# A change to a kernel

A Trainium2 kernel in raw Bass. Each change is traced through the code before it is run; then its result is given, and at the end why.

## The inputs

From the reference program:

~~~python
kernel_name = 'mk_conv_preact_d2_conv_nchw48_2c24cf'
~~~

The reference program's inputs, by name, type and shape:

~~~text
x: float32 [2, 48, 512, 512]
L0_conv_qkv_w: float32 [144, 48, 1, 1]
L0_conv_dw_w: float32 [144, 1, 3, 3]
L0_conv_proj_w: float32 [48, 48, 1, 1]
L0_conv_temperature: float32 [8, 1, 1]
L1_conv_down_w: float32 [48, 48, 5]
L1_conv_down_b: float32 [48]
L1_conv_right_w: float32 [48, 48, 5]
L1_conv_right_b: float32 [48]
L1_conv_left_w: float32 [48, 48, 5]
L1_conv_left_b: float32 [48]
~~~

## The kernel

This version passes the check below. Parts that the changes do not touch are left out, as marked.

~~~python
from contextlib import ExitStack
import concourse.bass as bass
from concourse import mybir
F32 = mybir.dt.float32
F32R = mybir.dt.float32r
ALU = mybir.AluOpType
ACT = mybir.ActivationFunctionType
AX = mybir.AxisListType
B, C, H, W = 2, 48, 512, 512
HEADS = 8
HC = C // HEADS
N = 4
TOK = W // N
HD = HC * N * N
ODD = 64
PP = ODD + C
T = 16
G = H // T
NP = T // 2
NQ = NP + 1
NB = T // N
W2 = W // 2
# ... lines 23 to 27 left out
def flat(ap):
    return ap.rearrange("p a b -> p (a b)")
def program(nc, x, wqkv, dwqkv, projT, temp, down_w, down_b, right_w, right_b, left_w, left_b,
            gstat, gsel, g112, ident, out):
    def dram(name, shape):
# ... lines 33 to 39 stand in the diff
    l_cols = dram("l_cols", (G, PP, B, H // 2, T))
    with ExitStack() as whole:
        def sem(name):
            return whole.enter_context(nc.semaphore(name))
        def keep(name, shape, dt=F32):
# ... lines 45 to 53 left out
        attT = keep("attT", [HD, B, HEADS, HD])
        x1_stats = keep("x1_stats", [PP, B, G * NP, 6])
        gn1_scale = keep("gn1_scale", [PP, B])
        gn1_bias = keep("gn1_bias", [PP, B])
        g112_sb = keep("g112_sb", [PP, PP])
        eye = keep("eye", [TOK, TOK])
        setup_and_stats(nc, sem, x, wqkv, dwqkv, gstat, gsel, g112, ident, w_high, w_low, g112_sb, eye,
                        gn0_scale, gn0_bias, top_scale, top_bias, end_scale, end_bias)
# ... lines 62 to 68 stand in the diff
        scan(nc, sem, steps_sems, "down", down_w, down_b, x1_scan, d_rows, gn1_scale, gn1_bias)
# ... lines 70 to 76 stand in the diff
    link(nc.vector.tensor_tensor(out, out, root, ALU.add))
    link(nc.vector.tensor_scalar(out, out, 0.5, None, ALU.mult))
    link(nc.vector.reciprocal(out, out))
def setup_and_stats(nc, sem, x, wqkv, dwqkv, gstat, gsel, g112, ident, w_high, w_low, g112_sb, eye,
                    gn0_scale, gn0_bias, top_scale, top_bias, end_scale, end_bias):
    CH, FM = 8192, 512
    BC = 128
    NCH = B * C * H * W // BC // CH
    PER = CH // FM
    xv = x.rearrange("b c h w -> (b c h w)").rearrange("(p n f) -> p n f", p=BC, f=CH)
    with ExitStack() as ctx:
        def sb(name, shape):
            return ctx.enter_context(nc.sbuf_tensor(name, shape, F32))
# ... lines 90 to 102 left out
        cleared, params = sem("cleared"), sem("params")
        chunk = [sem("chunk0"), sem("chunk1")]
        chunk_used = [sem("chunk_used0"), sem("chunk_used1")]
        dv_step = sem("setup_dve")
        mean_ready, group_mean, mv_ready, group_mv = sem("mean_ready"), sem("group_mean"), sem("mv_ready"), sem("group_mv")
        var_ready, root_ready = sem("var_ready"), sem("root_ready")
        NPARAM = 4 + 2 + 6
        with nc.Block() as block:
            @block.sync
            def _(sp):
                sp.dma_start(xs[:, 0], xv[:, 0]).then_inc(chunk[0], 16)
                sp.dma_start(xs[:, 1], xv[:, 1]).then_inc(chunk[1], 16)
                sp.dma_start(gstat_sb[:], gstat).then_inc(params, 16)
                sp.dma_start(gsel_sb[:], gsel).then_inc(params, 16)
                sp.dma_start(g112_sb[:], g112).then_inc(params, 16)
                sp.dma_start(eye[:], ident).then_inc(params, 16)
                sp.wait_ge(cleared, 1)
                for r in range(2):
                    half = slice(ODD * r, ODD * r + C)
                    sp.dma_start(w1[half, :], wqkv).then_inc(params, 16)
                for cfg, r, ty in ((0, 0, 0), (0, 1, 1), (1, 0, 2), (2, 1, 0), (3, 0, 1), (3, 1, 2)):
                    half = slice(ODD * r, ODD * r + C)
                    sp.dma_start(dw[half, cfg], dwqkv[ty].unsqueeze(0).broadcast_to([C, 3, 3 * C])).then_inc(params, 16)
                with sp.Fori(1, NCH // 2) as i:
                    for s in range(2):
                        sp.wait_ge(chunk_used[s], i)
                        sp.dma_start(xs[:, s], xv[:, bass.ds(2 * i + s, 1)]).then_inc(chunk[s], 16)
            @block.vector
            def _(v):
                nc.vector.memset(w1[:], 0.0)
                nc.vector.memset(dw[:], 0.0).then_inc(cleared, 1)
                with v.Fori(0, NCH // 2) as i:
                    for s in range(2):
                        v.wait_ge(chunk[s], 16 * i + 16)
                        for j in range(PER):
                            last = nc.vector.bn_stats(stats[:, bass.ds((2 * i + s) * PER + j, 1), :],
# ... lines 139 to 141 left out
                def link(ins):
                    n[0] += 1
                    ins.then_inc(dv_step, 1)
# ... lines 145 to 151 left out
                nc.vector.tensor_tensor(mv[:, 1:2], mv[:, 1:2], diff[:], ALU.add).then_inc(mv_ready, 1)
                v.wait_ge(group_mv, 1)
                sel = ps_sel[:, 0:2 * B].rearrange("p (b two) -> p b two", two=2)
                nc.vector.tensor_scalar(var[:], sel[:, :, 1], GN_EPS, None, ALU.add).then_inc(var_ready, 1)
# ... lines 156 to 164 left out
                for cfg in range(CFG):
                    for tx in range(3):
                        ins = nc.vector.tensor_tensor(dense[:, cfg, tx], dw[:, cfg, tx], w1[:], ALU.mult)
# ... lines 168 to 171 left out
            def _(act):
                act.wait_ge(var_ready, 1)
                nc.scalar.activation(root[:], var[:], ACT.Sqrt).then_inc(root_ready, 1)
            @block.tensor
            def _(pe):
                pe.wait_ge(params, 16 * NPARAM)
                pe.wait_ge(mean_ready, 1)
                nc.tensor.matmul(ps_mean[:, 0:1], gstat_sb[:], diff[:], start=True, stop=True).then_inc(group_mean, 1)
                pe.wait_ge(mv_ready, 1)
                for b in range(B):
                    last = nc.tensor.matmul(ps_sel[:, 2 * b:2 * b + 2], gsel_sb[:, b], mv[:], start=True, stop=True)
                last.then_inc(group_mv, 1)
def load_pairs(eng, x, b, dst, g, landed, top=False, end=False):
    rows = x[b].rearrange("c (m two) w -> two c m w", two=2)
    a = 1 if top else 0
    e = NQ - 1 if end else NQ
    if top or end:
        eng.dma_start(dst[0:C, a:NQ], rows[1, :, NP * g - 1 + a:NP * g - 1 + NQ]).then_inc(landed, 16)
        eng.dma_start(dst[ODD:PP, 0:e], rows[0, :, NP * g:NP * g + e]).then_inc(landed, 16)
    else:
        eng.dma_start(dst[0:C, :], rows[1, :, bass.ds(NP * g - 1, NQ)]).then_inc(landed, 16)
        eng.dma_start(dst[ODD:PP, :], rows[0, :, bass.ds(NP * g, NQ)]).then_inc(landed, 16)
# ... lines 194 to 200 left out
def attention(nc, sem, x, w_high, w_low, norm0, temp, eye, v_blocks, attT):
    HQ = 2 * HEADS
    QKV = 3 * C
    with ExitStack() as ctx:
        def sb(name, shape, dt=F32):
            return ctx.enter_context(nc.sbuf_tensor(name, shape, dt))
# ... lines 207 to 209 left out
        with ExitStack() as inner:
# ... lines 211 to 225 left out
            tiles_clear, zero_ready, sums_clear = sem("tiles_clear"), sem("zero_ready"), sem("sums_clear")
            def per_batch(name):
                return [sem(f"{name}_b{b}") for b in range(B)]
            raw_in = [[sem(f"qk_raw_in_b{b}_{s}") for s in range(2)] for b in range(B)]
# ... lines 230 to 233 left out
            v_stored = [[sem(f"v_stored_b{b}_{s}") for s in range(2)] for b in range(B)]
# ... lines 235 to 240 left out
            with nc.Block() as block:
                @block.gpsimd
                def _(pool):
                    nc.gpsimd.memset(raw[:], 0.0)
                    nc.gpsimd.memset(x_high[:].bitcast(F32), 0.0)
                    nc.gpsimd.memset(x_low[:].bitcast(F32), 0.0).then_inc(tiles_clear, 1)
                @block.sync
                def _(sp):
                    sp.wait_ge(tiles_clear, 1)
                    for b in range(B):
                        for s in range(2):
                            if b:
                                sp.wait_ge(low_ready[b - 1], G - 1 + s)
                            load_pairs(sp, x, b, raw[:, s], s, raw_in[b][s], top=s == 0)
                        with sp.Fori(1, G // 2 - 1) as i:
                            for s in range(2):
                                sp.wait_ge(low_ready[b], 2 * i + s - 1)
                                load_pairs(sp, x, b, raw[:, s], 2 * i + s, raw_in[b][s])
                        for s in range(2):
                            sp.wait_ge(low_ready[b], G - 3 + s)
                            load_pairs(sp, x, b, raw[:, s], G - 2 + s, raw_in[b][s], end=s == 1)
                @block.scalar
                def _(act):
                    def high(b, g, s, q):
                        act.wait_ge(normed[b], NQ * g + q + 1)
                        nc.scalar.copy(x_high[:, s, q, :, 1:TOK + 1],
                                       raw[:, s, q].rearrange("p (j m) -> p m j", m=N)).then_inc(high_ready[b], 1)
                    def v_block(b, n, g, i):
# ... lines 269 to 272 left out
                        nc.scalar.copy(v_out[:, half, :, i % 2, :], vt_ps[:]).then_inc(vt_moved[b], 1)
# ... lines 274 to 278 left out
                    def group(b, g, s, first, last_group=False):
                        for i in range(NB):
                            n = NB * g + i
                            for dy in (0, 2):
                                if not last_group:
                                    slot = 2 * i + dy // 2 - 1
                                    if slot == 0 and not first:
                                        act.wait_ge(conv_done[b], N * NB * g)
# ... lines 287 to 292 left out
                                act.wait_ge(conv_done[b], N * n + dy + 1)
                                move(nc.scalar.copy, i % 2, dy).then_inc(act_moved[b], 1)
# ... lines 295 to 297 left out
                    for b in range(B):
                        if b:
                            act.wait_ge(conv_done[b - 1], N * NB * G)
# ... lines 301 to 317 left out
                def _(pe):
# ... lines 319 to 330 left out
                    def group(b, g, s, first):
                        pe.wait_ge(low_ready[b], g + 1)
                        for i in range(NB):
                            n = NB * g + i
                            for dy in range(N):
                                if not (first and i == 0 and dy < 2):
                                    if dy % 2 == 0:
                                        pe.wait_ge(act_moved[b], 2 * n + dy // 2)
                                    else:
                                        pe.wait_ge(dve_moved[b], 2 * n + dy // 2)
# ... lines 341 to 378 left out
                def _(v):
# ... lines 380 to 383 left out
                    def norm(b, g, s, q):
                        scale, bias = norm_factors(norm0, b, g, q)
                        nc.vector.tensor_scalar(raw[:, s, q], raw[:, s, q], scale, bias, ALU.mult, ALU.add).then_inc(normed[b], 1)
                    def low(b, g, s, q):
                        v.wait_ge(high_ready[b], NQ * g + q + 1)
                        ins = nc.vector.tensor_tensor(x_low[:, s, q, :, 1:TOK + 1],
                                                      raw[:, s, q].rearrange("p (j m) -> p m j", m=N),
                                                      x_high[:, s, q, :, 1:TOK + 1], ALU.subtract)
                        if q == NQ - 1:
                            ins.then_inc(low_ready[b], 1)
                    def group(b, g, s, first, last_group=False):
                        for i in range(NB):
# ... lines 396 to 399 left out
                            for dy in (1, 3):
                                slot = 2 * i + dy // 2
                                if not last_group:
                                    if slot == 0:
                                        v.wait_ge(raw_in[b][1 - s], 32 if first else 16 * (g + 1 - (1 - s)) + 32)
                                    for q in pairs_at(slot):
                                        norm(b, g + 1, 1 - s, q)
                                v.wait_ge(conv_done[b], N * n + dy + 1)
                                move(nc.vector.tensor_copy, i % 2, dy).then_inc(dve_moved[b], 1)
# ... lines 409 to 419 left out
                            nc.vector.tensor_tensor(sums, sums, sq[:], ALU.add).then_inc(squared[b], 1)
# ... lines 421 to 436 left out
        softmax(nc, sem, sumsq, ones, gram_sb, temp, eye, attT)
def softmax(nc, sem, sumsq, ones, gram_sb, temp, eye, attT):
    HQ = 2 * HEADS
    with ExitStack() as ctx:
        def sb(name, shape):
            return ctx.enter_context(nc.sbuf_tensor(name, shape, F32))
# ... lines 443 to 452 left out
        params, norms, scaled = sem("att_params"), sem("norms"), sem("diag_ready")
        spread, negmax, exped, probs = sem("spread"), sem("negmax"), sem("exped"), sem("probs")
        turned, turned_moved, step = sem("turned"), sem("turned_moved"), sem("att_step")
        norm2_ready, norm_ready = sem("norm2_ready"), sem("norm_ready")
        with nc.Block() as block:
            @block.sync
            def _(sp):
                sp.dma_start(temp_sb[:], temp.broadcast_to([HD, HEADS])).then_inc(params, 16)
            @block.vector
            def _(v):
                n = [0]
                def link(ins):
                    n[0] += 1
                    ins.then_inc(step, 1)
                    v.wait_ge(step, n[0])
                v.wait_ge(params, 16)
                for b in range(B):
# ... lines 470 to 473 left out
                    rk = rnorm[:, b].rearrange("p (h two) -> p h two", two=2)[:, :, 1]
                    link(nc.vector.tensor_tensor(rk, rk, temp_sb[:], ALU.mult))
                    for h in range(HEADS):
                        ins = nc.vector.tensor_scalar(diag[:, h], eye[0:HD, 0:HD], rnorm[:, b, 2 * h + 1:2 * h + 2], None, ALU.mult)
                    ins.then_inc(scaled, 1)
                    v.wait_ge(spread, b + 1)
                    for h in range(HEADS):
                        ins = nc.vector.tensor_scalar(att[:, h], gram_sb[:, b, h], rnorm[:, b, 2 * h:2 * h + 1], None, ALU.mult)
                    link(ins)
# ... lines 483 to 488 left out
                    for h in range(HEADS):
                        ins = nc.vector.tensor_scalar(prob[:, h], prob[:, h], total[:, h:h + 1], None, ALU.mult)
                    ins.then_inc(probs, 1)
                    v.wait_ge(turned, b + 1)
                    nc.vector.tensor_copy(attT[:, b].rearrange("p (f h) d -> p f (h d)", f=2),
                                          ps[:, :, 0:4 * HD]).then_inc(turned_moved, 1)
            @block.scalar
            def _(act):
                for b in range(B):
                    act.wait_ge(norm2_ready, b + 1)
                    nc.scalar.activation(norm[:], norm2[:], ACT.Sqrt).then_inc(norm_ready, 1)
                    act.wait_ge(negmax, b + 1)
                    for h in range(HEADS):
                        nc.scalar.activation(prob[:, h], att[:, h], ACT.Exp, bias=top[:, h:h + 1],
                                             accum_out=total[:, h:h + 1]).then_inc(exped, 1)
            @block.tensor
            def _(pe):
                for b in range(B):
                    if b:
                        pe.wait_ge(turned_moved, b)
                    for k in range(HQ):
                        last = nc.tensor.matmul(ps[:, 0, k:k + 1], sumsq[:, b, k], ones[:, 0:1], start=True, stop=True)
                    last.then_inc(norms, 1)
                    pe.wait_ge(scaled, b + 1)
                    for half in range(2):
                        last = nc.tensor.matmul(ps[:, half, 0:4 * HD], ones[0:HD, :],
                                                flat(diag[:, 4 * half:4 * half + 4]), start=True, stop=True)
                    last.then_inc(spread, 1)
                    pe.wait_ge(probs, b + 1)
# ... lines 518 to 524 stand in the diff
        def sb(name, shape):
            return ctx.enter_context(nc.sbuf_tensor(f"{name}_b{b}", shape, F32))
        def s_(name):
            return sem(f"{name}_b{b}")
        res = sb("res", [PP, 2, NP, W])
        v_in = sb("v_in", [HD, 2, HEADS, NB, TOK])
        mixed = sb("mixed", [TOK, 2, N * N, ODD])
# ... lines 532 to 538 stand in the diff
        cleared, proj_in = s_("mix_cleared"), s_("proj_in")
# ... lines 540 to 548 stand in the diff
        with nc.Block() as block:
            @block.sync
            def _(sp):
                def load_v(g, s):
                    sp.dma_start(v_in[:, s].rearrange("p h i n -> p h (i n)"),
                                 v_blocks[b, bass.ds(g, 1)].rearrange("g p h n -> (g p) h n")).then_inc(v_landed[s], 16)
                def load_res(g, s):
                    rows = x[b].rearrange("c (m two) w -> two c m w", two=2)
# ... lines 557 to 565 stand in the diff
                    sp.dma_start(projd[ODD * q:ODD * q + C, ODD * q:ODD * q + C], projT).then_inc(proj_in, 16)
                load_res(0, 0)
                load_v(1, 1)
                load_res(1, 1)
                with sp.Fori(1, G // 2) as i:
                    for s in range(2):
                        sp.wait_ge(att_done, NB * (2 * i + s - 1))
                        load_v(2 * i + s, s)
                        sp.wait_ge(summed, NM * (2 * i + s - 1))
                        load_res(2 * i + s, s)
                        store(2 * i + s - 2, s)
                for s in range(2):
# ... lines 578 to 584 stand in the diff
                    for m in ms:
                        if not (first and m < NBANK):
                            pe.wait_ge(summed, NM * g + m - NBANK + 1)
                        nc.tensor.matmul(o_ps[:, m % NBANK], projd[:], flat(turned[:, s, m]),
                                         start=True, stop=True).then_inc(o_done, 1)
                def turn(n, slot, first):
                    pe.wait_ge(taken, n + 1)
                    if not first:
                        pe.wait_ge(turn_moved, n)
                    for m in range(NM):
                        last = nc.tensor.transpose(t_ps[:, m], flat(mixed[:, slot, 2 * m:2 * m + 2])[:, 0:PP], eye[:])
                    last.then_inc(turn_done, 1)
                def group(g, s, first):
                    pe.wait_ge(v_landed[s], 8 * (g - s) + 16)
                    for i in range(NB):
                        n = NB * g + i
                        if not (first and i == 0):
                            pe.wait_ge(taken, n)
                        for h in range(HEADS):
                            last = nc.tensor.matmul(a_ps[:, h // 4, (h % 4) * HD:(h % 4 + 1) * HD], v_in[:, s, h, i, :],
                                                    attT[:, b, h], start=True, stop=True)
                        last.then_inc(att_done, 1)
                        if i:
                            turn(n - 1, (i - 1) % 2, first and i == 1)
                        if not first:
                            if i == 0:
                                pe.wait_ge(turn_moved, n)
                            project(g - 1, 1 - s, (2 * i, 2 * i + 1), isinstance(g, int))
                    turn(NB * g + NB - 1, (NB - 1) % 2, False)
# ... lines 614 to 616 left out
                with pe.Fori(1, G // 2) as i:
                    group(2 * i, 0, False)
                    group(2 * i + 1, 1, False)
                pe.wait_ge(turn_moved, NB * G)
                project(G - 1, 1, range(NM), False)
            @block.scalar
            def _(act):
# ... lines 624 to 637 stand in the diff
                            act.wait_ge(turn_done, n - 1)
                        act.wait_ge(att_done, n + 1)
                        take(0, i % 2)
                        take(1, i % 2).then_inc(taken, 1)
                        if i:
# ... lines 643 to 670 stand in the diff
                    for dx2 in range(2):
                        m = 2 * dy + dx2
                        v.wait_ge(o_done, NM * g + m + 1)
                        for q in range(2):
                            ins = nc.vector.tensor_tensor(
                                scan_t[ODD * q:ODD * q + C, s, dy:T:N, dx2:W2:2],
                                o_ps[ODD * q:ODD * q + C, m % NBANK].rearrange("p (i j) -> p i j", j=TOK),
                                res[ODD * r:ODD * r + C, s, q0:NP:2, 2 * dx2 + q:W:N], ALU.add)
                        ins.then_inc(summed, 1)
                    v.wait_ge(summed, NM * g + 2 * dy + 2)
                    for half in range(2):
                        at = dy + 2 * N * half
                        nc.vector.bn_stats(x1_stats[:, b, bass.ds(NP * g + 2 * dy + half, 1), :],
                                           scan_t[:, s, at:at + N + 1:N, :])
                def group(g, s, first, free):
                    for i in range(NB):
                        if not first:
                            if i == 0:
# ... lines 689 to 695 stand in the diff
                group(2, 0, False, None)
                group(3, 1, False, 16)
                with v.Fori(2, G // 2) as i:
                    group(2 * i, 0, False, 16 * i - 16)
# ... lines 700 to 706 stand in the diff
    with ExitStack() as ctx:
        mean = ctx.enter_context(nc.sbuf_tensor("gn1_mean", [PP, B], F32))
        var = ctx.enter_context(nc.sbuf_tensor("gn1_var", [PP, B], F32))
        mv = ctx.enter_context(nc.sbuf_tensor("gn1_mv", [PP, B, 2], F32))
        off = ctx.enter_context(nc.sbuf_tensor("gn1_off", [PP, B], F32))
        gm = ctx.enter_context(nc.sbuf_tensor("gn1_gm", [PP, B], F32))
        root = ctx.enter_context(nc.sbuf_tensor("gn1_root", [PP, B], F32))
        sum_ready, root_ready = sem("gn1_sum_ready"), sem("gn1_root_ready")
        ps = ctx.enter_context(nc.psum_tensor("gn1_ps", [PP, 2, 512], F32))
        step, mean_ready, group_mean, var_ready, group_var = (
            sem("gn1_step"), sem("gn1_mean_ready"), sem("gn1_group_mean"), sem("gn1_var_ready"), sem("gn1_group_var"))
        with nc.Block() as block:
            @block.vector
            def _(v):
                n = [0]
                def link(ins):
                    n[0] += 1
                    ins.then_inc(step, 1)
                    v.wait_ge(step, n[0])
                for b in range(B):
                    link(nc.vector.bn_aggr(mv[:, b], x1_stats[:, b]))
# ... lines 728 to 732 left out
                nc.vector.tensor_tensor(var[:], mv[:, :, 1], off[:], ALU.add).then_inc(var_ready, 1)
                v.wait_ge(group_var, 1)
                nc.vector.tensor_scalar(var[:], ps[:, 1, 0:B], GN_EPS, None, ALU.add).then_inc(sum_ready, 1)
# ... lines 736 to 738 left out
            @block.scalar
            def _(act):
                act.wait_ge(sum_ready, 1)
                nc.scalar.activation(root[:], var[:], ACT.Sqrt).then_inc(root_ready, 1)
            @block.tensor
            def _(pe):
                pe.wait_ge(mean_ready, 1)
                nc.tensor.matmul(ps[:, 0, 0:B], g112_sb[:], mean[:], start=True, stop=True).then_inc(group_mean, 1)
                pe.wait_ge(var_ready, 1)
                nc.tensor.matmul(ps[:, 1, 0:B], g112_sb[:], var[:], start=True, stop=True).then_inc(group_var, 1)
def scan(nc, sem, steps, way, taps, bias, src, dst, scale1, bias1):
    LP = W2
    RING = 8
    LEAD = 4
    n_params = 2 * K + 2 + (way == "up")
    norm = scale1 is not None
    relaid = way in ("up", "left")
    with ExitStack() as ctx:
        def sb(name, shape, dt=F32):
            return ctx.enter_context(nc.sbuf_tensor(f"{way}_{name}", shape, dt))
        def s_(name):
            return sem(f"{way}_{name}")
        u_in = sb("u_in", [PP, 2, T * B * LP])
        o_t = sb("o_t", [PP, 2, T * B * LP])
# ... lines 763 to 772 left out
        cleared, params, taps_ready = s_("cleared"), s_("params"), s_("taps_ready")
        loaded = [s_("loaded0"), s_("loaded1")]
        stored = [s_("stored0"), s_("stored1")]
        normed = s_("normed") if norm else None
        laid = s_("laid") if relaid else None
        conv_done, low_done, rough_ready, hi_ready, state_done, lo_ready = steps
        before_here = WAYS.index(way)
        convs0, states0 = (W - 1) * before_here, W * before_here
# ... lines 781 to 791 left out
        with nc.Block() as block:
            @block.sync
            def _(sp):
                sp.wait_ge(cleared, 1)
                for r in range(2):
                    sp.dma_start(b_sb[ODD * r:ODD * r + C], bias).then_inc(params, 16)
# ... lines 798 to 805 left out
                def load(g, s, first=False, last=False):
                    if way != "up":
                        at = g * -1 + (G - 1) if way == "left" else g
                        tile = one(src, at).rearrange("g p a b c -> (g p) (a b c)")
                        sp.dma_start(u_in[:, s], tile).then_inc(loaded[s], 16)
                        return
                    rows = u_in[:, s].rearrange("p (t x) -> p t x", t=T)
                    here = one(src, g * -1 + (G - 1)).rearrange("g p t b n -> (g p) t (b n)")
                    before = one(src, G - 1 if last else g * -1 + (G - 2)).rearrange("g p t b n -> (g p) t (b n)")
                    if first:
                        sp.dma_start(rows[:, T - 1:T], here[:, T - 1:T]).then_inc(params, 16)
                        sp.dma_start(rows[:, 1:T - 1], here[:, 0:T - 2]).then_inc(loaded[s], 16)
                    else:
                        sp.dma_start(rows[:, 1:T], here[:, 0:T - 1]).then_inc(loaded[s], 16)
                    sp.dma_start(rows[:, 0:1], before[:, T - 1:T]).then_inc(loaded[s], 16)
# ... lines 821 to 824 left out
                def store(g, s):
                    if relaid:
                        sp.wait_ge(laid, (T // LEAD) * g + T // LEAD)
                    else:
                        for b in range(B):
                            sp.wait_ge(state_done[b], states0 + T * g + T)
                    if way == "up":
                        for b in range(B):
                            tile = o_t[:, s].rearrange("p (b c x) -> p b c x", b=B, c=W // T)[:, b]
                            sp.dma_start(dst[:, :, b, bass.ds(g * -NP + NP * (G - 1), NP)].rearrange("c p h t -> p c (h t)"),
                                         tile).then_inc(stored[s], 16)
                    else:
                        at = g * -1 + (G - 1) if way == "left" else g
                        sp.dma_start(one(dst, at).rearrange("g p a b c -> (g p) (a b c)"), o_t[:, s]).then_inc(stored[s], 16)
# ... lines 839 to 849 left out
                for s in range(2):
                    sp.wait_ge(stored[s], 16 * STORES * (G // 2))
            @block.tensor
            def _(pe):
# ... lines 854 to 878 left out
            def _(v):
# ... lines 880 to 883 left out
                nc.vector.memset(o_t[32:64], 0.0).then_inc(cleared, 1)
# ... lines 885 to 894 left out
                def room(g, s, k):
                    if relaid:
                        if k % LEAD == 0:
                            v.wait_ge(laid, (T // LEAD) * g + k // LEAD - 1)
                    elif k == 0:
                        v.wait_ge(stored[s], 8 * STORES * (g - s))
# ... lines 901 to 904 left out
                def steps(g, start):
                    for k in range(start, 2 * T):
# ... lines 907 to 910 left out
                        for b in range(B):
                            v.wait_ge(conv_done[b], convs0 + T * g + k)
                            nc.vector.scalar_tensor_tensor(rough[:, b, k % 2], ps[:, b, 0:LP], b_sb[:, 0:1],
                                                           line(s, k % T, b), ALU.add, ALU.add).then_inc(rough_ready[b], 1)
                            v.wait_ge(low_done[b], convs0 + T * g + k)
                            v.wait_ge(rough_ready[b], states0 + T * g + k + 1)
                            nc.vector.tensor_tensor(state(s, k, b), ps_low[:, b, 0:LP], rough[:, b, k % 2],
                                                    ALU.add).then_inc(state_done[b], 1)
                steps(0, 1)
                with v.Fori(1, G // 2) as i:
                    steps(2 * i, 0)
            @block.gpsimd
            def _(pool):
                def steps(g):
                    for k in range(2 * T):
                        for b in range(B):
                            pool.wait_ge(hi_ready[b], states0 + T * g + k + 1)
                            pool.wait_ge(state_done[b], states0 + T * g + k + 1)
                            nc.gpsimd.tensor_tensor(lo[:, b, 1:LP + 1], state(k // T, k, b), hi[:, b, k % 2, 1:LP + 1],
                                                    ALU.subtract).then_inc(lo_ready[b], 1)
                pool.wait_ge(cleared, 1)
                with pool.Fori(0, G // 2) as i:
                    steps(2 * i)
            @block.scalar
            def _(act):
# ... lines 936 to 938 left out
                def lay(s, k, j):
                    b, m = j // 4 if way == "up" else j // 2, j % 4 if way == "up" else j % 2
                    at = RING - LEAD - k % RING
                    if way == "left":
                        to = o_t[:, s].rearrange("p (b n t) -> p b n t", b=B, t=T)[:, b, :, T - LEAD - k + 2 * m:T - LEAD - k + 2 * m + 2]
                        return nc.scalar.copy(to, ring[:, at + 2 * m:at + 2 * m + 2, b].rearrange("p t n -> p n t"))
                    r, q = m // 2, m % 2
                    h = (T - LEAD - k) // 2
                    tile = o_t[:, s].rearrange("p (b c h m q) -> p b h c m q", b=B, c=W // T, h=NP, q=2)
                    rows = ring[ODD * q:ODD * q + C, at + r:at + LEAD:2, b]
                    return nc.scalar.copy(tile[ODD * r:ODD * r + C, b, h:h + LEAD // 2, :, :, q],
                                          rows.rearrange("p t (c m) -> p t c m", c=W // T))
                def lay_block(g, s, k, at, of):
                    n_ops = 8 if way == "up" else 4
                    if at == 0 and k == 0 and not (isinstance(g, int) and g < 2):
                        act.wait_ge(stored[s], 8 * STORES * (g - s))
# ... lines 955 to 957 left out
                    for j in range(n_ops * at // of, n_ops * (at + 1) // of):
                        ins = lay(s, k, j)
                    if at == of - 1:
                        ins.then_inc(laid, 1)
                def steps(g, first=False, last=False):
                    for k in range(2 * T):
                        for b in range(B):
                            act.wait_ge(rough_ready[b], states0 + T * g + k + 1)
                            nc.scalar.copy(hi[:, b, k % 2, 1:LP + 1], rough[:, b, k % 2]).then_inc(hi_ready[b], 1)
                            if relaid and not (first and k < LEAD):
# ... lines 968 to 978 left out
                act.wait_ge(cleared, 1)
# ... lines 980 to 984 left out
                steps(0, first=True)
                with act.Fori(1, G // 2 - 1) as i:
                    steps(2 * i)
                steps(G - 2, last=True)
# ... lines 989 to 1040 stand in the diff
    group = np.arange(128) // parts
    same = (group[:, None] == group[None, :]).astype(np.float32) / np.float32(parts)
    chan = np.arange(B * C) // GROUP
    gsel = np.zeros((128, B, PP), np.float32)
    g112 = np.zeros((PP, PP), np.float32)
    own = (chan[:C, None] == chan[None, :C]).astype(np.float32) / np.float32(GROUP)
    for r in range(2):
        for b in range(B):
            gsel[:, b, ODD * r:ODD * r + C] = (group[:, None] == chan[None, b * C:(b + 1) * C]) / np.float32(parts)
        for q in range(2):
            g112[ODD * r:ODD * r + C, ODD * q:ODD * q + C] = own / 2
    return {"gstat": same, "gsel": gsel, "g112": g112, "ident": np.eye(TOK, dtype=np.float32)}
def kernel(**inputs):
# ... lines 1054 to 1059 left out
    arrays = {
# ... lines 1061 to 1064 left out
        "projT": a["L0_conv_proj_w"].reshape(C, C).T,
# ... lines 1066 to 1074 left out
    out = nc.dram_tensor("out", (B, C, H, W), F32, kind="ExternalOutput").ap()
# ... lines 1076 to 1078 left out
~~~

## The check

Each version is built for the chip and then run in the instruction-level simulator with its race detector on. The run must end, and the outputs must be finite and agree with the reference within bounds. A version can fail by a data race, a semaphore race, a deadlock, NaN or inf, wrong values, a read of memory that it has not written, or a refusal by the build. The simulator fills memory that was never written with NaN and refuses most reads of bytes that still belong to an earlier tile.

## Change 1, to the kernel above

~~~diff
--- before.py
+++ after.py
@@ -33,7 +33,6 @@
         return nc.dram_tensor(name, shape, F32).ap()
     v_blocks = dram("v_blocks", (B, G, HD, HEADS, NB * TOK))
     x1_scan = dram("x1_scan", (G, PP, T, B, W2))
-    x1_rows = dram("x1_rows", (B, G, PP, NP, W))
     d_rows = dram("d_rows", (G, PP, T, B, W2))
     u_cols = dram("u_cols", (G, PP, B, H // 2, T))
     r_cols = dram("r_cols", (G, PP, T, B, H // 2))
@@ -62,7 +61,7 @@
         norm0 = (gn0_scale, gn0_bias, top_scale, top_bias, end_scale, end_bias)
         attention(nc, sem, x, w_high, w_low, norm0, temp, eye, v_blocks, attT)
         for b in range(B):
-            mix_values(nc, sem, b, x, projT, eye, attT, v_blocks, x1_scan, x1_rows, x1_stats)
+            mix_values(nc, sem, b, x, projT, eye, attT, v_blocks, x1_scan, x1_stats)
         combine_stats(nc, sem, x1_stats, g112_sb, gn1_scale, gn1_bias)
         steps_sems = [[sem(f"{name}{b}") for b in range(B)] for name in ("conv_done", "low_done", "rough_ready", "hi_ready",
                                                                   "state_done", "lo_ready")]
@@ -70,7 +69,7 @@
         scan(nc, sem, steps_sems, "up", down_w, down_b, d_rows, u_cols, None, None)
         scan(nc, sem, steps_sems, "right", right_w, right_b, u_cols, r_cols, None, None)
         scan(nc, sem, steps_sems, "left", left_w, left_b, r_cols, l_cols, None, None)
-        final_sum(nc, sem, x1_rows, l_cols, out)
+        final_sum(nc, sem, x1_scan, l_cols, out)
 def inverse_root(nc, link, out, value, root):
     link(nc.vector.reciprocal(out, root))
     link(nc.vector.tensor_tensor(out, out, value, ALU.mult))
@@ -518,7 +517,7 @@
                     for h in range(HEADS):
                         last = nc.tensor.transpose(ps[:, h // 4, (h % 4) * HD:(h % 4 + 1) * HD], prob[:, h], eye[0:HD, 0:HD])
                     last.then_inc(turned, 1)
-def mix_values(nc, sem, b, x, projT, eye, attT, v_blocks, x1_scan, x1_rows, x1_stats):
+def mix_values(nc, sem, b, x, projT, eye, attT, v_blocks, x1_scan, x1_stats):
     NM = N * N // 2
     NBANK = 4
     with ExitStack() as ctx:
@@ -532,7 +531,6 @@
         turned = sb("turned", [PP, 2, NM, NB, TOK])
         projd = sb("projd", [PP, PP])
         scan_t = sb("scan_t", [PP, 2, T, W2])
-        rows_t = sb("rows_t", [PP, 2, NP, W])
         a_ps = ctx.enter_context(nc.psum_tensor(f"a_ps{b}", [TOK, 2, 512], F32))
         t_ps = ctx.enter_context(nc.psum_tensor(f"t_ps{b}", [PP, NM, TOK], F32))
         o_ps = ctx.enter_context(nc.psum_tensor(f"o_ps{b}", [PP, NBANK, 512], F32))
@@ -540,9 +538,8 @@
         v_landed, res_landed = [s_("v_landed0"), s_("v_landed1")], [s_("res_landed0"), s_("res_landed1")]
         att_done, taken = s_("att_done"), s_("taken")
         turn_done, turn_moved, o_done = s_("turn_done"), s_("turn_moved"), s_("o_done")
-        summed, rows_done = s_("summed"), s_("rows_done")
+        summed = s_("summed")
         scan_out = [s_("scan_out0"), s_("scan_out1")]
-        rows_out = [s_("rows_out0"), s_("rows_out1")]
         def take(half, slot):
             dst = mixed[:, slot, :, 4 * HC * half:4 * HC * (half + 1)].rearrange("p s (h c) -> p h s c", c=HC)
             return nc.scalar.copy(dst, a_ps[:, half, 0:4 * HD].rearrange("p (h s c) -> p h s c", s=N * N, c=HC))
@@ -557,9 +554,8 @@
                     for r in range(2):
                         sp.dma_start(res[ODD * r:ODD * r + C, s], rows[r, :, bass.ds(NP * g, NP)]).then_inc(res_landed[s], 16)
                 def store(g, s):
-                    sp.wait_ge(rows_done, N * g + N)
+                    sp.wait_ge(summed, NM * (g + 1))
                     sp.dma_start(x1_scan[bass.ds(g, 1), :, :, b].rearrange("g p t w -> (g p) t w"), scan_t[:, s]).then_inc(scan_out[s], 16)
-                    sp.dma_start(x1_rows[b, bass.ds(g, 1)].rearrange("g p t w -> (g p) t w"), rows_t[:, s]).then_inc(rows_out[s], 16)
                 load_v(0, 0)
                 sp.wait_ge(cleared, 1)
                 for q in range(2):
@@ -578,7 +574,6 @@
                     store(G - 2 + s, s)
                 for s in range(2):
                     sp.wait_ge(scan_out[s], 16 * (G // 2))
-                    sp.wait_ge(rows_out[s], 16 * (G // 2))
             @block.tensor
             def _(pe):
                 def project(g, s, ms, first):
@@ -624,14 +619,7 @@
                 def turned_out(n, s, i):
                     act.wait_ge(turn_done, n + 1)
                     nc.scalar.copy(turned[:, s, :, i, :], t_ps[:]).then_inc(turn_moved, 1)
-                def rows(g, s, dy):
-                    act.wait_ge(summed, NM * g + 2 * dy + 2)
-                    for q in range(2):
-                        ins = nc.scalar.copy(
-                            rows_t[ODD * (dy % 2):ODD * (dy % 2) + C, s, dy // 2:NP:2, q:W:2],
-                            scan_t[ODD * q:ODD * q + C, s, dy:T:N, :])
-                    ins.then_inc(rows_done, 1)
-                def group(g, s, first, free):
+                def group(g, s, first):
                     for i in range(NB):
                         n = NB * g + i
                         if not (first and i < 2):
@@ -643,28 +631,18 @@
                             if i == 1 and not (isinstance(g, int) and g < 2):
                                 act.wait_ge(o_done, NM * (g - 1))
                             turned_out(n - 1, s, i - 1)
-                        if not first:
-                            if i == 0 and free is not None:
-                                act.wait_ge(rows_out[1 - s], free)
-                            rows(g - 1, 1 - s, i)
                     turned_out(NB * g + NB - 1, s, NB - 1)
                 act.wait_ge(cleared, 1)
-                group(0, 0, True, None)
-                group(1, 1, False, None)
-                group(2, 0, False, None)
-                group(3, 1, False, 16)
-                with act.Fori(2, G // 2) as i:
-                    group(2 * i, 0, False, 16 * i - 16)
-                    group(2 * i + 1, 1, False, 16 * i)
-                act.wait_ge(rows_out[1], 16 * (G // 2 - 1))
-                for dy in range(N):
-                    rows(G - 1, 1, dy)
+                group(0, 0, True)
+                group(1, 1, False)
+                with act.Fori(1, G // 2) as i:
+                    group(2 * i, 0, False)
+                    group(2 * i + 1, 1, False)
             @block.vector
             def _(v):
                 nc.vector.memset(projd[:], 0.0)
                 nc.vector.memset(mixed[:], 0.0)
-                nc.vector.memset(scan_t[:], 0.0)
-                nc.vector.memset(rows_t[:], 0.0).then_inc(cleared, 1)
+                nc.vector.memset(scan_t[:], 0.0).then_inc(cleared, 1)
                 v.wait_ge(cleared, 1)
                 def sums(g, s, dy):
                     r, q0 = dy % 2, dy // 2
@@ -689,7 +667,6 @@
                                 v.wait_ge(res_landed[1 - s], 16 * (g - 1 - (1 - s)) + 32)
                                 if free is not None:
                                     v.wait_ge(scan_out[1 - s], free)
-                                    v.wait_ge(rows_done, N * (g - 2))
                             sums(g - 1, 1 - s, i)
                 group(0, 0, True, None)
                 group(1, 1, False, None)
@@ -700,7 +677,6 @@
                     group(2 * i + 1, 1, False, 16 * i)
                 v.wait_ge(res_landed[1], 16 * G)
                 v.wait_ge(scan_out[1], 16 * (G // 2 - 1))
-                v.wait_ge(rows_done, N * (G - 2))
                 for dy in range(N):
                     sums(G - 1, 1, dy)
 def combine_stats(nc, sem, x1_stats, g112_sb, gn1_scale, gn1_bias):
@@ -989,52 +965,75 @@
                 if relaid:
                     for at in range(2 * LEAD):
                         lay_block(G - 1, 1, T - LEAD, at, 2 * LEAD)
-def final_sum(nc, sem, x1_rows, l_cols, out):
+def final_sum(nc, sem, x1_scan, l_cols, out):
+    D = 4
     with ExitStack() as ctx:
         def sb(name, shape):
             return ctx.enter_context(nc.sbuf_tensor(name, shape, F32))
-        res = sb("fin_res", [PP, 2, NP, W])
-        lt = sb("fin_l", [PP, 2, G, NP, T])
-        o_t = sb("fin_out", [PP, 2, NP, W])
-        landed = [sem("fin_in0"), sem("fin_in1")]
-        added = sem("fin_added")
-        stored = [sem("fin_stored0"), sem("fin_stored1")]
+        xt = sb("fin_x", [PP, 2, T, W2])
+        lt = sb("fin_l", [PP, D, G, NP, T])
+        rows_t = sb("fin_rows", [PP, D, NP, W])
+        x_in, l_in = [sem("fin_x_in0"), sem("fin_x_in1")], [sem(f"fin_l_in{s}") for s in range(D)]
+        laid, added = sem("fin_laid"), sem("fin_added")
+        stored = [sem(f"fin_stored{s}") for s in range(D)]
         with nc.Block() as block:
             @block.sync
             def _(sp):
-                def load(g, b):
-                    sp.dma_start(res[:, b], x1_rows[b, bass.ds(g, 1)].rearrange("g p h w -> (g p) h w")).then_inc(landed[b], 16)
-                    sp.dma_start(lt[:, b].rearrange("p c h t -> p c (h t)"),
-                                 l_cols[:, :, b, bass.ds(NP * g, NP)].rearrange("c p h t -> p c (h t)")).then_inc(landed[b], 16)
-                for b in range(B):
-                    load(0, b)
-                with sp.Fori(1, G) as g:
-                    for b in range(B):
-                        sp.wait_ge(added, 2 * g - 1 + b)
-                        load(g, b)
+                def load_x(g, b):
+                    sp.dma_start(xt[:, b], x1_scan[bass.ds(g, 1), :, :, b].rearrange("g p t w -> (g p) t w")).then_inc(x_in[b], 16)
+                def load_l(g, b, s):
+                    sp.dma_start(lt[:, s].rearrange("p c h t -> p c (h t)"),
+                                 l_cols[:, :, b, bass.ds(NP * g, NP)].rearrange("c p h t -> p c (h t)")).then_inc(l_in[s], 16)
+                def store(g, b, s):
+                    dst = out[b].rearrange("c (m two) w -> two c m w", two=2)
+                    for r in range(2):
+                        sp.dma_start(dst[r, :, bass.ds(NP * g, NP)], rows_t[ODD * r:ODD * r + C, s]).then_inc(stored[s], 16)
+                def turn(i, s, first):
+                    g, b = 2 * i + s // 2, s % 2
+                    if not (first and s < 2):
+                        sp.wait_ge(laid, 4 * i + s - 1)
+                    load_x(g, b)
+                    if not first:
+                        sp.wait_ge(added, 4 * i + s - 3)
+                    load_l(g, b, s)
+                    if not (first and s < 3):
+                        sp.wait_ge(added, 4 * i + s - 2)
+                        back = 4 + s - 3
+                        store(2 * i - 2 + back // 2, back % 2, back % D)
+                for s in range(D):
+                    turn(0, s, True)
+                with sp.Fori(1, G // 2) as i:
+                    for s in range(D):
+                        turn(i, s, False)
+                for s in range(1, D):
+                    sp.wait_ge(added, 2 * G - D + s + 1)
+                    store(G - 2 + s // 2, s % 2, s)
+                for s in range(D):
+                    sp.wait_ge(stored[s], 16 * G)
+            @block.scalar
+            def _(act):
+                def lay(i, s, first):
+                    act.wait_ge(x_in[s % 2], 32 * i + 16 * (s // 2) + 16)
+                    if not first:
+                        act.wait_ge(stored[s], 32 * i)
+                    for dy in range(N):
+                        for q in range(2):
+                            ins = nc.scalar.copy(rows_t[ODD * (dy % 2):ODD * (dy % 2) + C, s, dy // 2:NP:2, q:W:2],
+                                                 xt[ODD * q:ODD * q + C, s % 2, dy:T:N, :])
+                    ins.then_inc(laid, 1)
+                for s in range(D):
+                    lay(0, s, True)
+                with act.Fori(1, G // 2) as i:
+                    for s in range(D):
+                        lay(i, s, False)
             @block.vector
             def _(v):
-                def group(g, first):
-                    for b in range(B):
-                        v.wait_ge(landed[b], 32 * g + 32)
-                        if not first:
-                            v.wait_ge(stored[b], 32 * g)
-                        nc.vector.tensor_tensor(o_t[:, b].rearrange("p h (c t) -> p h c t", t=T),
-                                                res[:, b].rearrange("p h (c t) -> p h c t", t=T),
-                                                lt[:, b].rearrange("p c h t -> p h c t"), ALU.add).then_inc(added, 1)
-                group(0, True)
-                with v.Fori(1, G) as g:
-                    group(g, False)
-            @block.scalar
-            def _(act):
-                with act.Fori(0, G) as g:
-                    for b in range(B):
-                        act.wait_ge(added, 2 * g + b + 1)
-                        dst = out[b].rearrange("c (m two) w -> two c m w", two=2)
-                        for r in range(2):
-                            act.dma_start(dst[r, :, bass.ds(NP * g, NP)], o_t[ODD * r:ODD * r + C, b]).then_inc(stored[b], 16)
-                for b in range(B):
-                    act.wait_ge(stored[b], 32 * G)
+                with v.Fori(0, G // 2) as i:
+                    for s in range(D):
+                        v.wait_ge(laid, 4 * i + s + 1)
+                        v.wait_ge(l_in[s], 16 * i + 16)
+                        rows = rows_t[:, s].rearrange("p h (c t) -> p h c t", t=T)
+                        nc.vector.tensor_tensor(rows, rows, lt[:, s].rearrange("p c h t -> p h c t"), ALU.add).then_inc(added, 1)
 def constants():
     import numpy as np
     parts = 128 // (B * 16)
~~~

### Trace

1. The diff, hunk by hunk.
- `program`: DRAM tensor `x1_rows` goes; `mix_values` loses that argument; `final_sum` receives `x1_scan`.
- `mix_values`: `rows_t`, `rows_done` and `rows_out` go.
- `store` waits on `summed` at `NM * (g + 1)`; the second DMA and the final `rows_out` waits go.
- Scalar block: `rows` goes; the peel shrinks to two groups, then `Fori(1, G // 2)`.
- Vector block: `cleared` moves to the `scan_t` memset; two `rows_done` waits go.
- `final_sum`: new tiles `xt` [112, 2, 16, 256], `lt` [112, 4, 32, 8, 16], `rows_t` [112, 4, 8, 512]; semaphores `x_in`, `l_in`, `laid`, `added`, `stored`; sync loads and stores, scalar lays, vector adds in place.

2. The new store wait, with NM = 8, G = 32. `sums` increments `summed` once per `dx2`, twice per `dy`, eight per group. Group 0 is complete at 8, group 15 at 128, group 31 at 256, matching `NM * (g + 1)`. The old wait, `rows_done` at `4g + 4`, implied `summed >= 8g + 2*3 + 2`, the same value. In the loop `store(2i + s - 2, s)` needs `8 * (2i + s - 1)`, which the wait two lines above already asked for. Only the vector engine increments `summed`, so the count is unambiguous.

3. Removed waits in `mix_values`. `v.wait_ge(rows_done, ...)` kept the vector engine from overwriting `scan_t` under the scalar reads, and those reads are gone. The remaining readers are the store DMA, guarded by `v.wait_ge(scan_out[1 - s], free)`, and `bn_stats` on the vector engine itself. Does the rewrite of slot s pass an earlier `bn_stats`? In the group of sums on the other slot that lies between, `v.wait_ge(summed, NM * g + 2 * dy + 2)` waits for an increment on a vector instruction issued after that `bn_stats`; the Trainium skill, page "PSUM — Partial Sum Buffer", gives the vector queue as strict FIFO, so the wait covers it. The removed wait did not cover the last two `bn_stats` of a group: `rows` waited on `summed`, which is raised before the `bn_stats` of the same `dy` issue. The scalar waits on `summed` and `rows_out` guarded `scan_t` reads and `rows_t` writes only; `take` and `turned_out` keep `turn_done`, `att_done` and `o_done`.

4. The scalar peel. Group 2 is now a loop trip. `isinstance(g, int) and g < 2` is false for a loop value, as it was for the integer 2, so `o_done >= 8 * (g - 1)` is waited for: 8 at g = 2, 240 at g = 31. Groups 0, 1 and 2 to 31 are all run. `cleared` still hangs on the last memset, now of `scan_t`.

5. Counting in `final_sum`. Let k = 4i + s run from 0 to 63, with g = k // 2, b = k % 2, slot k % 4. `laid` and `added` each reach k + 1 after item k.
- `load_x` at k waits `laid >= k - 1`, the end of lay k − 2, the last reader of `xt[:, b]`. Checked at k = 2 (1), k = 4 (3), k = 63 (62).
- `load_l` waits `added >= k - 3`, the end of add k − 4, the last reader of that `lt` slot.
- The store waits `added >= k - 2`, so item k − 3. With `back = s + 1`: k = 3 gives `store(0, 0, 0)`; k = 4 gives `store(0, 1, 1)`; k = 5 gives `store(1, 0, 2)`; k = 6 gives `store(1, 1, 3)`; k = 63 gives `store(30, 0, 0)`, item 60.
- The tail waits for 62, 63, 64 and stores (30, 1, 1), (31, 0, 2), (31, 1, 3), items 61 to 63.
Each slot sees 16 stores of two DMAs, 512 = `16 * G`. Every item is stored once.

6. Consumer waits and cycles. `x_in[s % 2]` at `32i + 16(s // 2) + 16` equals 16(g + 1). One load per `b` is in flight, since the next waits on `laid`. `l_in[s]` at `16i + 16` behaves alike through `added`. `stored[s] >= 32i` covers both DMAs of item k − 4, and the next store on that slot depends on lay k, so no later increment fills the count. Is there a cycle? Lay k needs load k and the store of k − 4, issued in turn k − 1. Turn k waits on lay k − 2 and adds k − 4 and k − 3, all of which need only earlier turns. No deadlock follows.

7. Values and space. The `lay` copy uses the slices of the old `rows`: partitions start at 0 or 64, count 48, free shape [2, 256] on both sides. `xt` holds what `scan_t[:, s]` stored, at the same `[g, :, :, b]` index. The "down" scan loads `x1_scan` as `src` and stores to `d_rows`; no printed line writes `x1_scan` later. Bytes per partition: `xt` 32 KiB, `lt` 64 KiB, `rows_t` 64 KiB, total 160 KiB against 96 before. `attT` adds 2·8·96·4 = 6144 bytes and `x1_stats` 2·256·6·4 = 12288; other `keep` lines are left out, so the total cannot be formed. The printed part, about 179 KiB, is under the ≈208 KiB usable.

8. Who writes `rows_t` in `final_sum` before its first read? The only writer before the add is `nc.scalar.copy(rows_t[ODD * (dy % 2):ODD * (dy % 2) + C, ...])`: partitions 0–47 for even `dy`, 64–111 for odd. The add reads `rows = rows_t[:, s]`, all 112 partitions. Partitions 48–63 are written by no copy, DMA or memset. In the old code `nc.vector.memset(rows_t[:], 0.0)` filled them, the store carried all 112 partitions to `x1_rows`, and the load into `res[:, b]` wrote all 112. That memset is removed and the new block has none. `lt` and `xt` are loaded over all 112 partitions, so they are covered.

9. What those bytes hold. `fin_rows` is allocated after the four scans have released their tiles. Each scan held `u_in` and `o_t`, each 2·16·2·256·4 = 64 KiB per partition; `u_in` is loaded over all 112 partitions and `o_t[32:64]` is memset. The new tiles take 160 KiB of at most about 190 KiB free, so `fin_rows` very probably overlaps released space whose partitions 48–63 were written. The simulator refuses most reads of bytes that belong to an earlier tile. The first such read is the add at i = 0, s = 0, after `laid >= 1` and `l_in[0] >= 16`. Were the bytes untouched, the add would still read memory that it has not written, in partitions 48–63, which `store` never sends out.

10. Weighing. The counts in steps 2 to 6 close with no race and no cycle, and the layouts agree. The read of step 8 happens on every schedule, at the first add of `final_sum`. A refusal for space would come earlier but is not shown by the printed sizes. The forecast is a refused read of `rows_t` partitions 48–63, unwritten under that name and still holding an earlier tile's data.

Verdict before the run: it reads memory that it has not written, or goes out of bounds (chance of passing: 8 in 100).

### Result

The version read memory that it had not written, or went out of bounds.

~~~text
RuntimeError: Attempt to read data for sbuf tensor fin_rows (id: 109) accessed memory that's potentially conflicting with
  - left_o_t (line 734, 
~~~

## Trying a fix

Step 8 found it: `fin_rows` is `rows_t`, whose partitions 48–63 no copy in `lay` writes before the add; `left_o_t` is the earlier owner. The message is cut, so its ranges are unseen. A repair must write those partitions before the copies share partitions 32–47.

~~~diff
--- before.py
+++ after.py
@@ -976,4 +976,5 @@
         x_in, l_in = [sem("fin_x_in0"), sem("fin_x_in1")], [sem(f"fin_l_in{s}") for s in range(D)]
         laid, added = sem("fin_laid"), sem("fin_added")
+        cleared = sem("fin_cleared")
         stored = [sem(f"fin_stored{s}") for s in range(D)]
         with nc.Block() as block:
@@ -1022,4 +1023,5 @@
                                                  xt[ODD * q:ODD * q + C, s % 2, dy:T:N, :])
                     ins.then_inc(laid, 1)
+                act.wait_ge(cleared, 1)
                 for s in range(D):
                     lay(0, s, True)
@@ -1029,4 +1031,5 @@
             @block.vector
             def _(v):
+                nc.vector.memset(rows_t[32:64], 0.0).then_inc(cleared, 1)
                 with v.Fori(0, G // 2) as i:
                     for s in range(D):
~~~

The memset covers the gap in all four slots. The scalar engine waits for `cleared` before its copies overwrite partitions 32–47, and the first add follows through `laid`. Later adds accumulate in 48–63, which `store` never sends. No tile grows; one semaphore is added. The first fault may have hidden a race or a wrong value later in `final_sum`, but the counts of steps 5 and 6 hold on recounting. Chance of passing: 90 in 100.

The patched version passed the check.

The run confirms that the add no longer reads unwritten bytes, and the check found no further fault behind it; the patched version was not run on a chip. The patch keeps the whole change, but it only quiets the check: partitions 48–63 are never sent out, so the stored output is the same with the memset or without it. The first `lay` now waits for the memset. Splitting the add into partitions 0–47 and 64–111 would be another place to mend. The try's sentence that a repair must write those partitions before the copies is therefore too strict: a split add needs no such write, and the order before the copies is needed only because this memset starts at partition 32 and so covers 32–47 as well.

## Why change 1 failed

The deciding rule comes from the check: most reads of bytes that still belong to an earlier tile are refused, a vector add's among them, whatever is done with the result. Before the change the add read `res[:, b]`, loaded over all 112 partitions from `x1_rows`, whose gap `nc.vector.memset(rows_t[:], 0.0)` had filled.

Only the checker objects: the Trainium skill, page "VectorE: DVE Perf Modes", describes each partition lane as an independent pipeline with no cross-lane path, and `store` sends only `rows_t[ODD * r:ODD * r + C, s]`. A chip run: not run.

The trace in hindsight. The forecast was right. Step 8 decided it, by setting the written partitions, 0–47 and 64–111, against the 112 read. Step 7 holds a false figure: it gives the free shape of the `lay` copy as [2, 256], but `dy // 2:NP:2` with NP = 8 and `dy:T:N` with T = 16 and N = 4 each pick four rows, so it is [4, 256] on both sides; the two sides still agree, and the forecast does not rest on it. Step 9 rested on a guess about where `fin_rows` is placed; the message settles that it overlaps an earlier tile. Step 7 could not form the space total because of left-out `keep` lines; the run reached the simulator, so the build had room. Which slot's add was refused is not named: step 9's "i = 0, s = 0" is the first unwritten read, likely the reported one. The trace named no second fault, and the patched version keeps the waits counted in steps 2 to 6.

To carry over. When a tile that is written in two partition ranges moves to another block, compare the partitions its writers cover with those each reader spans, and check whether the memset that filled the gap moved with it.
